# Layer-1 edge pass: the edge-attribute and node-window loads move from the sync queue to the scalar queue

A Trainium2 kernel in raw Bass, reviewed for correctness before it was run.

## The reference

~~~python
import numpy as np
import jax
import jax.numpy as jnp
def _softmax(x, axis=-1):
    return jax.nn.softmax(x, axis=axis)
def _gelu(x):
    return jax.nn.gelu(x, approximate=True)
def _silu(x):
    return jax.nn.silu(x)
def _sigmoid(x):
    return jax.nn.sigmoid(x)
def _layernorm(x, axis=-1, eps=1e-05):
    m = jnp.mean(x, axis=axis, keepdims=True)
    v = jnp.var(x, axis=axis, keepdims=True)
    return (x - m) / jnp.sqrt(v + eps)
def _scatter_add(tgt, idx, src, axis=0):
    return tgt.at[idx].add(src)
def _segment_sum(src, seg, n):
    return jax.ops.segment_sum(src, seg, n)
kernel_name = 'mk_gnn_preln_d2_gnn_r8_c65a3f'
def setup_inputs(seed: int=0):
    np.random.seed(seed)
    _w = jnp.asarray
    def _rec_inputs():
        import jax
        import jax.numpy as jnp
        _gk = jax.random.key(seed)
        x = -0.000202 + 1 * jax.random.normal(jax.random.fold_in(_gk, 1), (12500, 128), jnp.float32)
        _s = jax.random.randint(jax.random.fold_in(_gk, 2), (100000,), 0, 12500, jnp.int32)
        _d = jax.random.randint(jax.random.fold_in(_gk, 3), (100000,), 0, 12500, jnp.int32)
        _loop = jnp.arange(12500, dtype=jnp.int32)
        src = jnp.concatenate([_s, _d, _loop])
        dst = jnp.concatenate([_d, _s, _loop])
        _o = jnp.argsort(dst, stable=True)
        src = src[_o]
        dst = dst[_o]
        edge_attr_128 = -5.16925e-05 + 1.00005 * jax.random.normal(jax.random.fold_in(_gk, 11), (212500, 128), jnp.float32)
        return (x, src, dst, edge_attr_128)
    x, src, dst, edge_attr_128 = _rec_inputs()
    def _L0_gnn_setup():
        import jax, jax.numpy as jnp
        import numpy as np
        N_NODES = 6250
        N_EDGES = 200000
        IN_F = 128
        HEADS = 4
        HEAD_DIM = 32
        NEG_SLOPE = 0.2
        key = jax.random.key(seed)
        k1, k2, k3, k4 = jax.random.split(key, 4)
        x = jax.random.normal(k1, (N_NODES, IN_F), dtype=jnp.float32)
        edge_index = jax.random.randint(k2, (2, N_EDGES), 0, N_NODES, dtype=jnp.int64)
        W = jax.random.normal(k3, (HEADS * HEAD_DIM, IN_F), dtype=jnp.float32) * (1.0 / np.sqrt(IN_F))
        a = jax.random.normal(k4, (HEADS, 2 * HEAD_DIM), dtype=jnp.float32) * (1.0 / np.sqrt(2 * HEAD_DIM))
        return {'x': x, 'edge_index': edge_index, 'W': W, 'a': a}
    _L0_gnn_all = _L0_gnn_setup()
    _L0_gnn_in = {k: v for k, v in _L0_gnn_all.items() if k in ('W', 'a')}
    del _L0_gnn_all
    def _L1_gnn_setup():
        import jax, jax.numpy as jnp
        import numpy as np
        N_NODES = 6250
        N_EDGES = 100000
        HIDDEN = 128
        key = jax.random.key(seed)
        ks = jax.random.split(key, 6)
        h = jax.random.normal(ks[0], (N_NODES, HIDDEN), dtype=jnp.float32)
        edge_indices = jax.random.randint(ks[1], (2, N_EDGES), 0, N_NODES, dtype=jnp.int64)
        edge_attr = jax.random.normal(ks[2], (N_EDGES, HIDDEN), dtype=jnp.float32)
        scale = 1.0 / np.sqrt(3 * HIDDEN)
        W_weight = jax.random.normal(ks[3], (3 * HIDDEN, HIDDEN), dtype=jnp.float32) * scale
        b_weight = jnp.zeros((HIDDEN,), dtype=jnp.float32)
        W_gate = jax.random.normal(ks[4], (3 * HIDDEN, HIDDEN), dtype=jnp.float32) * scale
        b_gate = jnp.zeros((HIDDEN,), dtype=jnp.float32)
        return {'h': h, 'edge_indices': edge_indices, 'edge_attr': edge_attr, 'W_weight': W_weight, 'b_weight': b_weight, 'W_gate': W_gate, 'b_gate': b_gate}
    _L1_gnn_all = _L1_gnn_setup()
    _L1_gnn_in = {k: v for k, v in _L1_gnn_all.items() if k in ('W_weight', 'b_weight', 'W_gate', 'b_gate')}
    del _L1_gnn_all
    return {'x': x, 'src': src, 'dst': dst, 'edge_attr_128': edge_attr_128, 'L0_gnn_W': _L0_gnn_in['W'], 'L0_gnn_a': _L0_gnn_in['a'], 'L1_gnn_W_weight': _L1_gnn_in['W_weight'], 'L1_gnn_b_weight': _L1_gnn_in['b_weight'], 'L1_gnn_W_gate': _L1_gnn_in['W_gate'], 'L1_gnn_b_gate': _L1_gnn_in['b_gate']}
def reference(x, src, dst, edge_attr_128, L0_gnn_W, L0_gnn_a, L1_gnn_W_weight, L1_gnn_b_weight, L1_gnn_W_gate, L1_gnn_b_gate):
    import jax
    import jax.numpy as jnp
    def _L0_gnn_ref(x, edge_index, W, a):
        import jax, jax.numpy as jnp
        import numpy as np
        N_NODES = 6250
        N_EDGES = 200000
        IN_F = 128
        HEADS = 4
        HEAD_DIM = 32
        NEG_SLOPE = 0.2
        N = x.shape[0]
        h = (x @ W.T).reshape(N, HEADS, HEAD_DIM)
        src, dst = (edge_index[0], edge_index[1])
        a_src = a[:, :HEAD_DIM]
        a_dst = a[:, HEAD_DIM:]
        h_src = h[src]
        h_dst = h[dst]
        att = jnp.einsum('ehd,hd->eh', h_src, a_src) + jnp.einsum('ehd,hd->eh', h_dst, a_dst)
        att = jax.nn.leaky_relu(att, negative_slope=NEG_SLOPE)
        msgs = att[..., None] * h_src
        out = jax.ops.segment_sum(msgs, dst, num_segments=N)
        return out.reshape(N, HEADS * HEAD_DIM)
    def _L1_gnn_ref(h, edge_indices, edge_attr, W_weight, b_weight, W_gate, b_gate):
        import jax, jax.numpy as jnp
        import numpy as np
        N_NODES = 6250
        N_EDGES = 100000
        HIDDEN = 128
        row = edge_indices[0]
        col = edge_indices[1]
        edge_input = jnp.concatenate([h[row], h[col], edge_attr], axis=-1)
        messages = jax.nn.relu(edge_input @ W_weight + b_weight)
        gates = jax.nn.sigmoid(edge_input @ W_gate + b_gate)
        messages = messages * gates
        h_new = jax.ops.segment_sum(messages, row, num_segments=h.shape[0])
        return h_new
    edge_index = jnp.stack([src, dst])
    h = jnp.maximum(_layernorm(x, axis=-1), 0.0)
    x = x + _L0_gnn_ref(h, edge_index, L0_gnn_W, L0_gnn_a)
    h = jnp.maximum(_layernorm(x, axis=-1), 0.0)
    x = x + _L1_gnn_ref(h, edge_index, edge_attr_128, L1_gnn_W_weight, L1_gnn_b_weight, L1_gnn_W_gate, L1_gnn_b_gate)
    return x
_drawn_inputs = setup_inputs
def setup_inputs(seed=0):
    import zlib
    import numpy as np
    out = dict(_drawn_inputs(seed))
    spreads = {'L1_gnn_b_weight': (0.0, 0.1), 'L1_gnn_b_gate': (0.0, 0.1)}
    factors = {}
    for name, (base, spread) in spreads.items():
        noise = np.random.default_rng([zlib.crc32(name.encode()), seed]).standard_normal(out[name].shape)
        drawn = base * np.exp(spread * noise) if base else spread * noise
        out[name] = jnp.asarray(drawn.astype(out[name].dtype))
    for name, factor in factors.items():
        out[name] = (out[name] * factor).astype(out[name].dtype)
    return out
~~~

## The kernel before

This version passed the check below.

Parts that the change does not touch are left out, as marked.

~~~python
from contextlib import ExitStack
import concourse.bass as bass
from concourse import mybir
P = 128
F = 128
HEADS, HD = 4, 32
J = 8
GE = J * P
U = 4
V = 8
C = 4
PN = 128
NT = C * PN
TW = F + HEADS
YW = 2 * F + 1
XU = 4
B = 32
NODES_IN_BUCKET = 16
EPS = 1e-5
SLOPE = 0.2
FAR = -8.0
H = P // 2
LOW = 512
MIDDLE = 209 * LOW
ALU = mybir.AluOpType
ACT = mybir.ActivationFunctionType
AX = mybir.AxisListType
# ... lines 28 to 30 left out
def gnn_kernel(nc, x, src, dst, edge_attr, W, a, W_weight, b_weight, W_gate, b_gate, out):
    N, E = x.shape[0], src.shape[0]
    G = -(-E // (GE * U)) * U
    PAD = N + P
    PAD_SRC = -(-N // P) * P
    FULL, REST = E // GE, E % GE
    CH = [(k, min(P, G - k)) for k in range(0, G, P)]
    PADDED = [k for k, (g0, n) in enumerate(CH) if g0 + n > FULL]
    T = -(-N // NT)
    PN_LAST = (N - (T - 1) * NT) // C
    WINDOWS = -(-N // P)
    GU, GV = G // U, G // V
    GC = G + U
    TAIL = (G + 1) * GE - E
    KH = 2 * G + 4
    ZERO = -(-N // GU // 2) * 2
# ... lines 47 to 49 left out
    with ExitStack() as ctx:
        def sb(name, shape, dt=F32):
            return ctx.enter_context(nc.sbuf_tensor(name, shape, dt))
        def sem(name):
            return ctx.enter_context(nc.semaphore(name))
        def sems(name, n):
            return [sem(f"{name}{i}") for i in range(n)]
        def dram(name, shape, dt=F32):
            return nc.dram_tensor(name, shape, dt, kind="Internal").ap()
# ... lines 59 to 135 left out
        sdw = sb("sdw", [P, U, 3 * HEADS], BF16)
        nodes_w = sb("nodes_w", [P, U, 2 * F])
        ea = sb("ea", [P, U, J * F])
        gat = sb("gat", [P, U, J * TW])
        rows = sb("rows", [P, U, J, YW])
# ... lines 141 to 154 left out
        ps = ctx.enter_context(nc.psum_tensor("ps", [P, 8, 512], F32))
# ... lines 156 to 160 left out
        SCORES = F + J * B
# ... lines 162 to 169 left out
        pre = flat_gat[:, 0:2 * J * 2 * F].rearrange("p (r j f) -> p r j f", r=2, j=J)
        sig = ea[:, 0:2, :].rearrange("p r (j f) -> p r j f", j=J)
        by_src = to_node[:].rearrange("p r n -> p (r n)").rearrange("p (s u a n) -> p s u a n", s=U, u=J // 2, a=2)
        def fetched(v):
            return gat[:, v, :] if v < U else rows[:, v - U].rearrange("p j f -> p (j f)")[:, 0:J * TW]
        sums = [xn[:, k % XU, k // XU, :] for k in range(V)]
        table_of = [h % 4 for h in range(2 * V)]
# ... lines 177 to 184 left out
        def prep_real(k, s):
            return ea[:, 2 * k + s, :]
        diag = to_edge[:, 0, 0:4 * P].rearrange("p (c n) -> p c n", c=4)
        same = to_edge[:, 1, 0:2 * P].rearrange("p (h n) -> p h n", h=2)
# ... lines 189 to 207 left out
        a_first, a_second, b_first, b_second = sem("a_first"), sem("a_second"), sem("b_first"), sem("b_second")
        nodes_done = sem("nodes_done")
        past_waits = sem("past_waits")
        pass_dve = sems("pass_dve", 3)
        pass_go, pass_done = sems("pass_go", 3), sems("pass_done", 3)
        rel_up, ids_in = sems("rel_up", 2), sem("ids_in")
        spread_up, to_edge_up = sems("spread_up", 2), sems("to_edge_up", 2)
# ... lines 215 to 222 left out
        equal_ps, earlier_up, places_ps, picked_up, pos_up = (
            sem("equal_ps"), sem("earlier_up"), sem("places_ps"), sem("picked_up"), sem("pos_up"))
        ea_in, bw_in = sems("ea_in", U), sems("bw_in", U)
        ea_tp, ea_t, z1_up, part_up = sem("ea_tp"), sem("ea_t"), sem("z1_up"), sem("part_up")
        dve1, sidx_up = sem("dve1"), sem("sidx_up")
        placed = sems("placed", U)
        all_placed = sem("all_placed")
        rows_in, aw_in = sems("rows_in", U), sems("aw_in", U)
        back_up, near_up, to_node2, to_edge_ps, to_edge2 = sem("back_up"), sem("near_up"), sem("to_node2"), sem("to_edge_ps"), sem("to_edge2")
        z2_up, pre_up, acts, m_up = sem("z2_up"), sem("pre_up"), sem("acts"), sem("m_up")
        sum_up, copied2 = sem("sum_up"), sem("copied2")
        zeroed, added, sums_added = sem("zeroed"), sems("added", 4), sem("sums_added")
        both_in, out_st, both_added = sems("both_in", 6), sems("out_st", 6), sem("both_added")
        late_added = sem("late_added")
        N_PADS, N_CONST = 1 + 2 * len(PADDED), 29 + 2 * len(PADDED)
        N_WEIGHT = 16 * (1 + 2 * HEADS + 6 + 2)
        def used(t):
            return PN_LAST if isinstance(t, int) and t == T - 1 else PN
        def node_rows(table, t):
            return table[bass.ds(t * NT, used(t) * C), :].rearrange("(p c) f -> p (c f)", c=C)
        LAST, LC = 10, N * F // P // 10
        flat_rows = rows[:].rearrange("p s j f -> p (s j f)")
        flat_ea = ea[:].rearrange("p s f -> p (s f)")
        def last_rows(table, k):
            return table[k * (N // LAST):(k + 1) * (N // LAST), :].rearrange("r f -> (r f)").rearrange("(p e) -> p e", p=P)
        def sums_a(k):
            return flat_rows[:, k % 6 * LC:(k % 6 + 1) * LC]
        def sums_b(k):
            return (flat_ea if k % 2 else flat_gat)[:, k % 6 // 2 * LC:(k % 6 // 2 + 1) * LC]
        def sums_c(k):
            at = (to_node, to_edge, msg, xt, t0, hot)[k % 6]
            at = at[:].rearrange({3: "p a b -> p (a b)", 4: "p a b c -> p (a b c)"}[len(at.shape)])
            return (at.bitcast(F32) if k % 6 == 5 else at)[:, 0:LC]
        def sums_d(k):
            at = (srcf, dstf, src_i, pos, key, xn)[k % 6]
            at = at[:].rearrange({3: "p a b -> p (a b)", 4: "p a b c -> p (a b c)"}[len(at.shape)])
            return (at.bitcast(F32) if k % 6 in (2, 4) else at)[:, 0:LC]
        def turned_near(s):
            return ps[:, s % 2, :].bitcast(BF16)[:, 0:4 * P]
        def slot_rounds(s, layer):
            return layer * (T // XU + (1 if s == 0 else 0))
        block = ctx.enter_context(nc.Block())
        @block.sync
        def _(sp):
            sp.wait_ge(consts, N_PADS)
            for k, (g0, n) in enumerate(CH):
                full = max(0, min(n, FULL - g0))
                for s, arr in enumerate((src, dst)):
                    even = full // 16 * 16
                    sp.dma_start(prep_int(k)[0:even, s, :], arr[g0 * GE:(g0 + even) * GE].rearrange(
                        "(g e) -> g e", e=GE)).then_inc(edges_in, 16)
                    if even < full:
                        sp.dma_start(prep_int(k)[even:full, s, :], arr[(g0 + even) * GE:(g0 + full) * GE].rearrange(
                            "(g e) -> g e", e=GE)).then_inc(edges_in, 16)
                    else:
                        sp.sem_inc(edges_in, 16)
                    if REST and g0 <= FULL < g0 + n:
                        sp.dma_start(prep_int(k)[full:full + 1, s, 0:REST],
                                     arr[FULL * GE:E].rearrange("(g e) -> g e", g=1)).then_inc(edges_in, 16)
                    else:
                        sp.sem_inc(edges_in, 16)
            def load_nodes(layer, t, i, s):
                sp.wait_ge(node_xd, layer * T + t + 1)
                sp.wait_ge(node_xn, layer * T + t + 1)
                sp.dma_start(xt[0:used(t), s].rearrange("p c f -> p (c f)"),
                             node_rows(x1 if layer else x, t)).then_inc(x_in[s], 16)
            def nodes(layer):
                with sp.Fori(0, T // XU) as i:
                    for s in range(XU):
                        load_nodes(layer, XU * i + s, i, s)
                load_nodes(layer, T - 1, T // XU, 0)
                if layer == 0:
                    for k in range(LAST):
                        sp.dma_start(last_rows(x1, k), last_rows(x, k)).then_inc(x_copied, 16)
                sp.wait_ge(nodes_done, layer + 1)
            def window_start(g):
                return sp.value_load(win_i[0:1, bass.ds(g, 1)], min_val=0, max_val=N)
            nodes(0)
            for at, n, rows_of, e in ((0, FULL // 2, 2, 0), (FULL // 2, FULL % 2, 1, 0), (FULL // 2, 1, FULL % 2, REST)):
                first = at * 2 * GE + (FULL % 2 * GE if e else 0)
                if e:
                    sp.dma_start(ids[at:at + 1, FULL % 2, 0:e], dst[first:E].rearrange("(g e) -> g e", g=1)).then_inc(
                        ids_in, 16)
                elif n and rows_of:
                    sp.dma_start(ids[at:at + n, 0:rows_of, :], dst[first:first + n * rows_of * GE].rearrange(
                        "(p c e) -> p c e", c=rows_of, e=GE)).then_inc(ids_in, 16)
                else:
                    sp.sem_inc(ids_in, 16)
            passes = sp.value_load(passes_i[0:1, 0, 2:3], min_val=1, max_val=WINDOWS)
            with sp.Fori(0, passes) as w:
                sp.wait_ge(pass_go[0], w + 1)
                sp.sem_inc(past_waits, 1)
                with sp.Fori(0, GU) as i:
                    for table in (late, later, latest):
                        sp.dma_start(table[bass.ds(i * ZERO, ZERO), :].rearrange("(p c) f -> p (c f)", c=2),
                                     zeros[0:ZERO // 2, :]).then_inc(zeroed, 16)
                    for s in range(U):
                        sp.wait_ge(expanded, U * (w * GU + i) + s + 1)
                        sp.sem_inc(past_waits, 1)
                        first = window_start(U * i + s)
                        sp.dma_start(sdw[:, s, :], score_dst[bass.ds(first, P), :]).then_inc(sdw_in[s], 16)
                sp.sem_inc(pass_done[0], 1)
            sp.wait_ge(pass_done[0], 2 * passes + 1)
            sp.sem_inc(past_waits, 1)
            def load_edges(g, s, n):
                whole, part = n // J, n % J
                if n == GE:
                    whole, part = P // 2, J
                last = whole + (P // 2 if n == GE else 1)
                rows_of = edge_attr[bass.ds(g * GE, n), :] if n else None
                if whole:
                    sp.dma_start(ea[0:whole, s, :], rows_of[0:whole * J, :].rearrange(
                        "(p j) f -> p (j f)", j=J)).then_inc(ea_in[s], 16)
                else:
                    sp.sem_inc(ea_in[s], 16)
                if part:
                    sp.dma_start(ea[whole:last, s, 0:part * F], rows_of[whole * J:n, :].rearrange(
                        "(p j) f -> p (j f)", j=part)).then_inc(ea_in[s], 16)
                else:
                    sp.sem_inc(ea_in[s], 16)
            for s in range(U):
                load_edges(s, s, GE)
            nodes(1)
            def load_window(turn, g, s):
                sp.wait_ge(z1_up, 4 * (U * turn + s + 1))
                sp.sem_inc(past_waits, 1)
                first = window_start(g)
                sp.dma_start(nodes_w[:, s, :], table_b[bass.ds(first, P), :]).then_inc(bw_in[s], 16)
            def load_part(turn, g, s, n):
                load_window(turn, g, s)
                load_edges(g, s, n)
            with sp.Fori(0, passes) as w:
                sp.wait_ge(pass_go[1], w + 1)
                sp.sem_inc(past_waits, 1)
                for s in range(U):
                    load_window(w * GU, s, s)
                with sp.Fori(0, GU - 2) as i:
                    for s in range(U):
                        load_part(w * GU + i + 1, U * i + U + s, s, GE)
                for s in range(U):
                    g = G - U + s
                    load_part(w * GU + GU - 1, g, s, GE if g < FULL else REST if g == FULL else 0)
                for s in range(U):
                    sp.wait_ge(z1_up, 4 * (U * (w * GU + GU) + s + 1))
                    sp.sem_inc(past_waits, 1)
                    load_edges(s, s, GE)
                sp.sem_inc(pass_done[1], 1)
            passes2 = sp.value_load(passes_i[0:1, 1, 2:3], min_val=1, max_val=2 * WINDOWS)
            for s in range(U):
                sp.wait_ge(ea_in[s], 32 * (passes * GU + 1))
            sp.sem_inc(past_waits, 1)
            sp.wait_ge(all_placed, 1)
            def load_rows(g, s):
                sp.dma_start(rows[:, s].rearrange("p (a j) f -> p a (j f)", a=2), parts[bass.ds(g * GE, GE), :].rearrange(
                    "(a p j) f -> p a (j f)", a=2, j=J // 2)).then_inc(rows_in[s], 16)
            with sp.Fori(0, passes2) as w:
                sp.wait_ge(pass_go[2], w + 1)
                sp.sem_inc(past_waits, 1)
                with sp.Fori(0, GU) as i:
                    for s in range(U):
                        sp.wait_ge(pre_up, 2 * (U * (w * GU + i) + s + 1))
                        load_rows(U * i + s, s)
                        for side in range(2):
                            first = sp.value_load(win_src_i[0:1, bass.ds(2 * (U * i + s) + side, 1)], min_val=0, max_val=N)
                            sp.dma_start(nodes_w[side * H:(side + 1) * H, s, :], table_a[bass.ds(first, H), :]).then_inc(
                                aw_in[s], 16)
                sp.sem_inc(pass_done[2], 1)
            sp.wait_ge(pass_done[2], 2 * passes2 + 1)
            for k in range(LAST):
                if k >= 6:
                    sp.wait_ge(out_st[k % 6], 16 * (k // 6))
                sp.dma_start(sums_a(k), last_rows(x1, k)).then_inc(both_in[k % 6], 16)
                if k >= 5:
                    sp.wait_ge(both_added, k - 4)
                    sp.dma_start(last_rows(out, k - 5), sums_a(k - 5)).then_inc(out_st[(k - 5) % 6], 16)
            for k in range(LAST - 5, LAST):
                sp.wait_ge(both_added, k + 1)
                sp.dma_start(last_rows(out, k), sums_a(k)).then_inc(out_st[k % 6], 16)
            for k in range(6):
                sp.wait_ge(out_st[k], 16 * len(range(k, LAST, 6)))
        @block.gpsimd
        def _(pool):
# ... lines 405 to 455 left out
            for s in range(XU):
                at = N + P // XU * s
                for table, empty, done in ((score_dst, zeros[:].bitcast(BF16)[0:P // XU, 0:3 * HEADS], t_stored),
                                           (table_b, zeros[0:P // XU, :], t_stored)):
                    pool.dma_start(table[at:at + P // XU, :], empty).then_inc(done[s], 16)
            pool.dma_start(table_a[N:N + P, :], zeros[:]).then_inc(tails, 16)
            pool.dma_start(x1[N:N + P, :], zeros[:, 0:F]).then_inc(tails, 16)
            pool.dma_start(table0[N:N + P, :], zeros[:, 0:TW]).then_inc(tails, 16)
            per = TAIL // 4
            whole = per // 4
            for k in range(4):
                at = E + k * per
                pool.dma_start(parts[at:at + 4 * whole, :].rearrange("(p c) f -> p c f", c=4),
                               tail[0:whole, :, :]).then_inc(placed[k], 16)
                pool.dma_start(parts[at + 4 * whole:at + per, :].rearrange("(p c) f -> p c f", p=1),
                               tail[0:1, 0:per % 4, :]).then_inc(placed[k], 16)
            def store_outs(layer, t, s):
                if layer == 0:
                    pool.wait_ge(scores_up, t + 1)
                    pool.sem_inc(past_waits, 1)
                    pool.dma_start(node_rows(table0, t),
                                   t0[0:used(t), s].rearrange("p c f -> p (c f)")).then_inc(t_stored[s], 16)
                    pool.dma_start(node_rows(score_dst, t),
                                   sd0[0:used(t), s].rearrange("p c k h -> p (c k h)")).then_inc(t_stored[s], 16)
                else:
                    pool.wait_ge(b_second, 2 * t + 4)
                    pool.sem_inc(past_waits, 1)
                    pool.dma_start(node_rows(table_b, t),
                                   ab[0:used(t), s, 1].rearrange("p c f -> p (c f)")).then_inc(t_stored[s], 16)
                    pool.wait_ge(a_second, 2 * t + 4)
                    pool.sem_inc(past_waits, 1)
                    pool.dma_start(node_rows(table_a, t),
                                   ab[0:used(t), s, 0].rearrange("p c f -> p (c f)")).then_inc(t_stored[s], 16)
# ... lines 489 to 500 left out
            pool.wait_ge(windows_known, 1)
            passes = pool.value_load(passes_i[0:1, 0, 2:3], min_val=1, max_val=WINDOWS)
            nc.gpsimd.memset(ids[FULL // 2 // 32 * 32:P], PAD).then_inc(nodes_done, 1)
            with pool.Fori(0, passes) as w:
                with pool.Fori(0, GV) as i:
                    for s in range(V):
                        pool.wait_ge(slot_up, w * G + V * i + s + 1)
                        pool.sem_inc(past_waits, 1)
                        for j in range(J):
                            nc.gpsimd.indirect_dma_start(
                                out=fetched(s)[:, j * TW:(j + 1) * TW], out_offset=None, in_=table0,
                                in_offset=bass.IndirectOffsetOnAxis(ap=sidx[:, s, j:j + 1], axis=0),
                            ).then_inc(gathered[s], 16)
            nodes(1)
            pool.sem_inc(nodes_done, 1)
            with pool.Fori(0, passes) as w:
                with pool.Fori(0, GU) as i:
                    turn = pool.snap(w * GU + i)
                    for s in range(U):
                        q = U * turn + s
                        pool.wait_ge(sidx_up, q + 1)
                        for j in range(J):
                            if j % 2 == 0:
                                pool.wait_ge(part_up, 4 * q + j // 2 + 5)
                                pool.sem_inc(past_waits, 1)
                            nc.gpsimd.indirect_dma_start(
                                out=parts, out_offset=bass.IndirectOffsetOnAxis(ap=sidx[:, s, j:j + 1], axis=0),
# ... lines 528 to 530 left out
            for s in range(U):
                pool.wait_ge(placed[s], 16 * J * GU * passes + 32)
            pool.sem_inc(all_placed, 1)
            passes2 = pool.value_load(passes_i[0:1, 1, 2:3], min_val=1, max_val=2 * WINDOWS)
            pool.wait_ge(zeroed, 48 * GU * passes)
            pool.sem_inc(past_waits, 1)
            for k, empty in enumerate((late[N:N + H, :], late[N + H:N + P, :], later[N:N + P, :], latest[N:N + P, :])):
                pool.dma_start(empty, zeros[0:empty.shape[0], 0:F]).then_inc(added[k], 16)
            with pool.Fori(0, passes2) as w:
                pool.wait_ge(pass_go[2], w + 1)
                pool.sem_inc(past_waits, 1)
                with pool.Fori(0, GV) as i:
                    turn = pool.snap(w * GV + i)
                    for s in range(V):
# ... lines 545 to 548 left out
                        for a in range(2):
                            k = table_of[2 * s + a]
                            pool.wait_ge(added[k], 16 * (table_of.count(k) * turn + table_of[:2 * s + a].count(k)) + 16)
                            pool.sem_inc(past_waits, 1)
                            pool.dma_start((x1, late, later, latest)[k][bass.ds(first[a], H), :], sums[s][a * H:(a + 1) * H, :],
                                           accum_op=ALU.add).then_inc(added[k], 16)
# ... lines 555 to 559 left out
        def _(pe):
# ... lines 561 to 700 left out
            with pe.Fori(0, passes) as w:
                pe.wait_ge(pass_go[0], w + 1)
                pe.sem_inc(past_waits, 1)
                spread_rel(0, 0, 0)
                for s in range(U):
# ... lines 706 to 724 left out
            def turn_edges(s, q, turn):
                pe.wait_ge(ea_in[s], 32 * (turn + 1))
                for h in range(2):
                    pe.wait_ge(ea_t, 2 * q + h + 1)
# ... lines 729 to 732 left out
            def edge_products(s, q, f, i, turn):
                pe.wait_ge(to_edge_up[1], f + 1)
                spread_rel(1, i, s + 1)
                pe.wait_ge(bw_in[s], 16 * (turn + 1))
                pe.wait_ge(ea_t, 2 * q + 4)
                for k in range(4):
                    pe.wait_ge(part_up, 4 * q + k + 1)
                    for j in range(2 * k, 2 * k + 2):
# ... lines 741 to 743 left out
                        mmi = pe.matmul(z, to_edge[:, s % 2, j * P:(j + 1) * P], nodes_w[:, s, :],
                                        start=False, stop=True)
                    mmi.then_inc(z1_up, 1)
            with pe.Fori(0, passes) as w:
                pe.wait_ge(pass_go[1], w + 1)
                pe.sem_inc(past_waits, 1)
                spread_rel(1, 0, 0)
                turn_edges(0, w * G, w * GU)
# ... lines 752 to 792 left out
            def by_src_step(s, q, turn, first):
                if s > 0 or not first:
                    add_sources((s - 1) % U, q - 1, turn if s > 0 else turn - 1)
                turn_over(s, q)
                if s >= 3 or not first:
                    sum_rows((s - 3) % U, q - 3)
            with pe.Fori(0, passes2) as w:
                for s in range(U):
                    by_src_step(s, w * G + s, w * GU, True)
                with pe.Fori(0, GU - 1) as i:
                    turn = pe.snap(w * GU + i + 1)
                    for s in range(U):
                        by_src_step(s, U * turn + s, turn, False)
# ... lines 806 to 809 left out
        def _(act):
# ... lines 811 to 889 left out
            act.wait_ge(x_copied, 16 * LAST)
            act.wait_ge(nodes_done, 1)
            act.wait_ge(windows_known, 2)
            passes = act.value_load(passes_i[0:1, 0, 2:3], min_val=1, max_val=WINDOWS)
            with act.Fori(0, passes) as w:
                act.wait_ge(pass_go[0], w + 1)
                act.sem_inc(past_waits, 1)
                with act.Fori(0, GU) as i:
                    turn = act.snap(w * GU + i)
                    for s in range(U):
                        q = U * turn + s
                        act.sem_inc(past_waits, 1)
                        first = act.value_load(win_i[0:1, bass.ds(U * i + s, 1)], min_val=0, max_val=N)
                        for h in range(2):
                            act.wait_ge(turned_ps, 8 * q + 8)
                            nc.scalar.activation(hot_t[:, s % 2, 4 * h:4 * h + 4, :], turned_b[:, 4 * h:4 * h + 4, :],
                                                 ACT.Copy).then_inc(turned_sb, 1)
                        act.wait_ge(x1_st, 16 * (q + 1))
                        act.sem_inc(past_waits, 1)
                        act.dma_start(x1w[:], x1[bass.ds(first, P), :]).then_inc(x1_in, 16)
                        for h in range(2):
                            act.wait_ge(equal_ps, 2 * q + h + 1)
                            nc.scalar.activation(earlier[:, 4 * h:4 * h + 4, :].rearrange("p j e -> p (j e)"),
                                                 ps[:, 3 + 3 * h, :], ACT.Relu, bias=less_three[:]).then_inc(earlier_up, 1)
                        act.wait_ge(copied0, q + 3)
                        act.dma_start(x1[bass.ds(first, P), :], x1o[:]).then_inc(x1_st, 16)
                act.wait_ge(x1_st, 16 * (w * G + G + 1))
                act.sem_inc(pass_done[0], 1)
            nodes(1)
            def evict_turned(s, q):
                for h in range(2):
                    act.wait_ge(ea_tp, 2 * q + h + 1)
                    nc.scalar.activation(eat[:, s % 2, h, :], ps[:, 2 + h, :], ACT.Copy).then_inc(ea_t, 1)
            def evict_rows(s, q, turn):
                act.wait_ge(placed[s], 16 * J * turn + 32)
                for k in range(4):
                    act.wait_ge(z1_up, 4 * U + 4 * q + k + 1)
                    nc.scalar.activation(rows[:, s, 2 * k:2 * k + 2, 0:2 * F],
                                         ps[:, 4 + k, :].rearrange("p (j f) -> p j f", j=2),
                                         ACT.Copy).then_inc(part_up, 1)
            with act.Fori(0, passes) as w:
                evict_turned(0, w * G)
                with act.Fori(0, GU - 1) as i:
                    turn = act.snap(w * GU + i)
                    for s in range(U):
                        q = U * turn + s
                        evict_turned(s + 1, q + 1)
                        evict_rows(s, q, turn)
                turn = act.snap(w * GU + GU - 1)
                for s in range(U):
                    q = U * turn + s
                    if s < U - 1:
                        evict_turned(s + 1, q + 1)
                    evict_rows(s, q, turn)
            passes2 = act.value_load(passes_i[0:1, 1, 2:3], min_val=1, max_val=2 * WINDOWS)
            def evict_edges(s, q):
                act.wait_ge(to_edge_ps, q + 1)
                act.wait_ge(z2_up, 4 * q + 4)
                nc.scalar.activation(to_edge[:, s % 2, 0:512], turned_near(s), ACT.Copy).then_inc(to_edge2, 1)
            def gate(s, q):
                for h in range(2):
                    act.wait_ge(pre_up, 2 * U + 2 * q + h + 1)
                    nc.scalar.activation(sig[:, s % 2, 4 * h:4 * h + 4, :], pre[:, s % 2, 4 * h:4 * h + 4, F:2 * F],
                                         ACT.Sigmoid).then_inc(acts, 1)
            def evict_sums(s, q):
                act.wait_ge(sum_up, q + 5)
                act.wait_ge(sums_added, q + 1)
                for a in range(2):
                    nc.scalar.activation(sums[s][a * H:(a + 1) * H, :], ps[a * H:(a + 1) * H, 2 + a, 0:F],
                                         ACT.Copy).then_inc(copied2, 1)
            def count_back(s, g, round):
                act.wait_ge(rows_in[s], 16 * round + 16)
                for a in range(2):
                    ins = nc.scalar.activation(back[:, s, 4 * a:4 * a + 4],
                                               rows[:, s, 4 * a:4 * a + 4, 2 * F:2 * F + 1].rearrange("p u o -> p (u o)"),
                                               ACT.Identity, scale=-1.0, bias=win_src[:, bass.ds(2 * g + a, 1)])
                ins.then_inc(back_up, 1)
            def widen(s, q):
                act.wait_ge(sum_up, q + 1)
                nc.scalar.activation(by_src[:, s], near[:, s].rearrange("p a n u -> p u a n"), ACT.Copy).then_inc(near_up, 1)
            def by_src_step(v, q, g, turn, first, last):
                s = v % U
                evict_edges(s, q)
                if v < V - 1 or not last:
                    count_back((s + 1) % U, g + 1, 2 * turn + (v + 1) // U)
                if v > 0 or not first:
                    gate((s - 1) % U, q - 1)
                if v > 1 or not first:
# ... lines 978 to 981 left out
            with act.Fori(0, passes2) as w:
                act.wait_ge(pass_go[2], w + 1)
                act.sem_inc(past_waits, 1)
                count_back(0, 0, w * GU)
                for v in range(V):
                    by_src_step(v, w * G + v, v, w * GV, True, False)
                with act.Fori(0, GV - 2) as i:
                    turn = act.snap(w * GV + i + 1)
                    for v in range(V):
                        by_src_step(v, V * turn + v, V * i + V + v, turn, False, False)
                turn = act.snap(w * GV + GV - 1)
                for v in range(V):
                    by_src_step(v, V * turn + v, G - V + v, turn, False, True)
# ... lines 995 to 997 left out
                for s in range(V - 3, V):
                    evict_sums(s, w * G + G - V + s)
            act.wait_ge(pass_done[2], 2 * passes2 + 1)
            act.sem_inc(past_waits, 1)
            for k in range(LAST):
                if k >= 6:
# ... lines 1004 to 1008 left out
        def _(dve):
# ... lines 1010 to 1012 left out
            dve.sem_inc(digits_up, 1)
            dve.sem_inc(z1_up, 4 * U)
            dve.sem_inc(pre_up, 2 * U)
            dve.sem_inc(z2_up, 8)
# ... lines 1017 to 1021 left out
            for k in range(3):
                dve.sem_inc(pass_done[k], 1)
            step = [0]
            def link(ins):
# ... lines 1026 to 1032 left out
            def passes_of(k, spans, bits):
                link(nc.vector.tensor_reduce(span_max[:, k:k + 1], spans, AX.X, ALU.max))
                link(nc.vector.tensor_copy(passes_i[:, k, 0:1], span_max[:, k:k + 1]))
                link(nc.vector.tensor_scalar(passes_i[:, k, 1:2], passes_i[:, k, 0:1], bits, None,
                                             ALU.arith_shift_right))
                link(nc.vector.tensor_scalar(passes_i[:, k, 2:3], passes_i[:, k, 1:2], 1.0, None, ALU.add))
                dve.sem_inc(windows_known, 1)
            def group_limits():
# ... lines 1041 to 1049 left out
                for c in range(4):
                    link(nc.vector.tensor_scalar(diag[:, c, :], ident[:], ends[:, c:c + 1], None, ALU.mult))
                dve.sem_inc(prep_diag, 1)
            def group_windows():
# ... lines 1054 to 1059 left out
            def keys():
# ... lines 1061 to 1063 left out
                low = prep_low.rearrange("p (g j) -> p g j", j=J)
                link(nc.vector.tensor_scalar(low, src_i[:, 0:G, :], 9, None, ALU.arith_shift_right))
                link(nc.vector.tensor_copy(key[:, 0:G, 0, :], low))
                link(nc.vector.tensor_scalar(low, src_i[:, 0:G, :], 4, B - 1, ALU.arith_shift_right, ALU.bitwise_and))
                link(nc.vector.tensor_copy(key[:, 0:G, 1, :], low))
            def take_stats(layer, t, i, s):
# ... lines 1070 to 1074 left out
                dve.wait_ge(node_dve, n + 1)
                dve.sem_inc(past_waits, 1)
                for c in range(C):
                    ins = nc.vector.bn_aggr(mv[0:PN, s, c, :], stats[0:PN, s, c, :])
# ... lines 1079 to 1139 left out
            def windows(phase, w, done):
                to, to_i, at, step = (win_src, win_src_i, start_src, H) if phase == 2 else (win, win_i, start, P)
                ops = 3 if phase == 2 else 7
                dve.wait_ge(pass_done[phase], done)
                nc.vector.tensor_scalar(to[:], at[:], float(N), None, ALU.min).then_inc(pass_dve[phase], 1)
                if phase < 2:
                    nc.vector.tensor_scalar(win_row[:], start_row[:], float(N), None, ALU.min).then_inc(
                        pass_dve[phase], 1)
                dve.wait_ge(pass_dve[phase], ops * w + (1 if phase == 2 else 2))
                nc.vector.tensor_copy(to_i[:], to[:]).then_inc(pass_dve[phase], 1)
                nc.vector.tensor_scalar(at[:], at[:], float(step), None, ALU.add).then_inc(pass_dve[phase], 1)
                if phase < 2:
                    nc.vector.tensor_scalar(start_row[:], start_row[:], float(step), None, ALU.add).then_inc(
                        pass_dve[phase], 1)
                    for c in range(2):
# ... lines 1155 to 1160 left out
            def relative(phase, of_edges, g, s):
                nc.vector.tensor_scalar(rel[:, s % U, :], of_edges, win[:, bass.ds(g, 1)], None, ALU.subtract).then_inc(
                    rel_up[phase], 1)
            def by_node(to):
# ... lines 1165 to 1259 left out
            def split_run(s, q, w):
# ... lines 1261 to 1266 left out
                dve.wait_ge(run_dve, 3 * q + w + 3)
                nc.vector.tensor_scalar(digits[:, s % 2], run_parts[:], middle[:], None, ALU.subtract).then_inc(
                    digits_up, 1)
                nc.vector.tensor_copy(run[:, 0, :], run[:, J, :]).then_inc(run_dve, 1)
# ... lines 1271 to 1339 left out
            with dve.Fori(0, passes) as w:
# ... lines 1341 to 1343 left out
                by_node(to_edge[:, 0, :]).then_inc(to_edge_up[1], 1)
                dve.wait_ge(nodes_done, 2)
                with dve.Fori(0, GU) as i:
                    turn = dve.snap(w * GU + i)
                    for s in range(U):
# ... lines 1349 to 1352 left out
                        dve.wait_ge(rel_up[1], f + 1)
                        nc.vector.tensor_scalar(above[:], at, 0.0, None, ALU.is_ge).then_inc(dve1, 1)
                        dve.wait_ge(to_edge_up[1], f + 1)
                        nc.vector.tensor_tensor(shift[:], pos[:, bass.ds(g, 1), :].rearrange("p g j -> p (g j)"),
# ... lines 1357 to 1368 left out
                        dve.wait_ge(spread_up[1], f + 2)
                        dve.wait_ge(z1_up, 4 * U + 4 * q)
                        by_node(to_edge[:, (s + 1) % 2, :]).then_inc(to_edge_up[1], 1)
            def compare(s, q, turn):
# ... lines 1373 to 1418 left out
_INS = ["x", "src", "dst", "edge_attr_128", "L0_gnn_W", "L0_gnn_a", "L1_gnn_W_weight", "L1_gnn_b_weight",
        "L1_gnn_W_gate", "L1_gnn_b_gate"]
def kernel(**inputs):
# ... lines 1422 to 1427 left out
    for name in _INS:
        v = _np.ascontiguousarray(inputs[name])
        arrays[f"in_{name}"] = v
        args.append(nc.dram_tensor(f"in_{name}", v.shape, _mybir.dt.from_np(v.dtype), kind="ExternalInput").ap())
    shape = arrays["in_x"].shape
    args.append(nc.dram_tensor("out_x", shape, _mybir.dt.float32, kind="ExternalOutput").ap())
# ... lines 1434 to 1437 left out
~~~

## The change

In the second edge pass, the scalar engine now issues the DMAs that refill `ea` and `nodes_w`, interleaved with its evictions of the transposed attributes and the product rows. A slot is refilled just after `evict_rows` has seen the products that used it, so the refill's wait is normally already met. The sync engine keeps only the first four edge loads and goes on to wait for the pass to end. `load_edges` becomes a shared helper that takes the issuing queue, and the scalar loop is peeled so that the short last group is still loaded with its true length.

~~~diff
--- before.py
+++ after.py
@@ -260,8 +260,24 @@
         def turned_near(s):
             return ps[:, s % 2, :].bitcast(BF16)[:, 0:4 * P]
         def slot_rounds(s, layer):
             return layer * (T // XU + (1 if s == 0 else 0))
+        def load_edges(queue, g, s, n):
+            whole, part = n // J, n % J
+            if n == GE:
+                whole, part = P // 2, J
+            last = whole + (P // 2 if n == GE else 1)
+            rows_of = edge_attr[bass.ds(g * GE, n), :] if n else None
+            if whole:
+                queue.dma_start(ea[0:whole, s, :], rows_of[0:whole * J, :].rearrange(
+                    "(p j) f -> p (j f)", j=J)).then_inc(ea_in[s], 16)
+            else:
+                queue.sem_inc(ea_in[s], 16)
+            if part:
+                queue.dma_start(ea[whole:last, s, 0:part * F], rows_of[whole * J:n, :].rearrange(
+                    "(p j) f -> p (j f)", j=part)).then_inc(ea_in[s], 16)
+            else:
+                queue.sem_inc(ea_in[s], 16)
         block = ctx.enter_context(nc.Block())
         @block.sync
         def _(sp):
             sp.wait_ge(consts, N_PADS)
@@ -323,51 +339,11 @@
                         sp.dma_start(sdw[:, s, :], score_dst[bass.ds(first, P), :]).then_inc(sdw_in[s], 16)
                 sp.sem_inc(pass_done[0], 1)
             sp.wait_ge(pass_done[0], 2 * passes + 1)
             sp.sem_inc(past_waits, 1)
-            def load_edges(g, s, n):
-                whole, part = n // J, n % J
-                if n == GE:
-                    whole, part = P // 2, J
-                last = whole + (P // 2 if n == GE else 1)
-                rows_of = edge_attr[bass.ds(g * GE, n), :] if n else None
-                if whole:
-                    sp.dma_start(ea[0:whole, s, :], rows_of[0:whole * J, :].rearrange(
-                        "(p j) f -> p (j f)", j=J)).then_inc(ea_in[s], 16)
-                else:
-                    sp.sem_inc(ea_in[s], 16)
-                if part:
-                    sp.dma_start(ea[whole:last, s, 0:part * F], rows_of[whole * J:n, :].rearrange(
-                        "(p j) f -> p (j f)", j=part)).then_inc(ea_in[s], 16)
-                else:
-                    sp.sem_inc(ea_in[s], 16)
             for s in range(U):
-                load_edges(s, s, GE)
+                load_edges(sp, s, s, GE)
             nodes(1)
-            def load_window(turn, g, s):
-                sp.wait_ge(z1_up, 4 * (U * turn + s + 1))
-                sp.sem_inc(past_waits, 1)
-                first = window_start(g)
-                sp.dma_start(nodes_w[:, s, :], table_b[bass.ds(first, P), :]).then_inc(bw_in[s], 16)
-            def load_part(turn, g, s, n):
-                load_window(turn, g, s)
-                load_edges(g, s, n)
-            with sp.Fori(0, passes) as w:
-                sp.wait_ge(pass_go[1], w + 1)
-                sp.sem_inc(past_waits, 1)
-                for s in range(U):
-                    load_window(w * GU, s, s)
-                with sp.Fori(0, GU - 2) as i:
-                    for s in range(U):
-                        load_part(w * GU + i + 1, U * i + U + s, s, GE)
-                for s in range(U):
-                    g = G - U + s
-                    load_part(w * GU + GU - 1, g, s, GE if g < FULL else REST if g == FULL else 0)
-                for s in range(U):
-                    sp.wait_ge(z1_up, 4 * (U * (w * GU + GU) + s + 1))
-                    sp.sem_inc(past_waits, 1)
-                    load_edges(s, s, GE)
-                sp.sem_inc(pass_done[1], 1)
             passes2 = sp.value_load(passes_i[0:1, 1, 2:3], min_val=1, max_val=2 * WINDOWS)
             for s in range(U):
                 sp.wait_ge(ea_in[s], 32 * (passes * GU + 1))
             sp.sem_inc(past_waits, 1)
@@ -926,22 +902,45 @@
                     act.wait_ge(z1_up, 4 * U + 4 * q + k + 1)
                     nc.scalar.activation(rows[:, s, 2 * k:2 * k + 2, 0:2 * F],
                                          ps[:, 4 + k, :].rearrange("p (j f) -> p j f", j=2),
                                          ACT.Copy).then_inc(part_up, 1)
+            def load_window(turn, g, s):
+                act.wait_ge(z1_up, 4 * (U * turn + s + 1))
+                act.sem_inc(past_waits, 1)
+                start_node = act.value_load(win_i[0:1, bass.ds(g, 1)], min_val=0, max_val=N)
+                act.dma_start(nodes_w[:, s, :], table_b[bass.ds(start_node, P), :]).then_inc(bw_in[s], 16)
+            act.wait_ge(nodes_done, 2)
             with act.Fori(0, passes) as w:
+                act.wait_ge(pass_go[1], w + 1)
+                act.sem_inc(past_waits, 1)
+                for s in range(U):
+                    load_window(w * GU, s, s)
                 evict_turned(0, w * G)
-                with act.Fori(0, GU - 1) as i:
+                with act.Fori(0, GU - 2) as i:
                     turn = act.snap(w * GU + i)
                     for s in range(U):
                         q = U * turn + s
                         evict_turned(s + 1, q + 1)
                         evict_rows(s, q, turn)
+                        load_window(turn + 1, U * i + U + s, s)
+                        load_edges(act, U * i + U + s, s, GE)
+                turn = act.snap(w * GU + GU - 2)
+                for s in range(U):
+                    q, g = U * turn + s, G - U + s
+                    evict_turned(s + 1, q + 1)
+                    evict_rows(s, q, turn)
+                    load_window(turn + 1, g, s)
+                    load_edges(act, g, s, GE if g < FULL else REST if g == FULL else 0)
                 turn = act.snap(w * GU + GU - 1)
                 for s in range(U):
                     q = U * turn + s
                     if s < U - 1:
                         evict_turned(s + 1, q + 1)
                     evict_rows(s, q, turn)
+                    act.wait_ge(z1_up, 4 * (U * (turn + 1) + s + 1))
+                    act.sem_inc(past_waits, 1)
+                    load_edges(act, s, s, GE)
+                act.sem_inc(pass_done[1], 1)
             passes2 = act.value_load(passes_i[0:1, 1, 2:3], min_val=1, max_val=2 * WINDOWS)
             def evict_edges(s, q):
                 act.wait_ge(to_edge_ps, q + 1)
                 act.wait_ge(z2_up, 4 * q + 4)
~~~

## The check

The check is the build for the chip, then a run in the instruction-level simulator with its race detector on. The run must end, and the outputs must be finite and agree with the reference within bounds. The ways it can end:

A. it passes
B. a data race: two accesses to the same memory (SBUF, PSUM or DRAM) that nothing orders, a PSUM bank conflict among them
C. a semaphore race: a wait that different increments can meet, or an increment or clear that is not ordered with a wait and can change what the wait sees
D. deadlock or hang: instructions wait on each other for ever, whether the build finds the cycle, the simulator stops, or the run times out
E. NaN or inf turns up in an output or on the way
F. wrong values: finite, but they differ from the reference by more than the check allows
G. a read of memory that was never written or still holds another tile's data, or an access out of bounds
H. the build refuses the kernel: no space, an operand or instruction that the hardware rules do not allow, or a check of the builder such as low-precision accumulation
I. the chip stops the program with an error

## The review, before the run

Sizes: E = 212500 and GE = 1024 give FULL = 207, REST = 532, G = 208, GU = 52.

**Trip counts.** Per pass and slot, `bw_in[s]` gets one window load at the start, 50 in `Fori(0, GU - 2)` and one in the peeled turn. That is 52, and PE waits for `16 * (turn + 1)`. `ea_in[s]` gets 32 from SP once, then 50 + 1 + 1 reload = 52 loads of 32 per pass. PE's `32 * (turn + 1)` and SP's `32 * (passes * GU + 1)` both match. In the loop g is `U * i + U + s`, at most 203; the peeled turn covers 204 to 207. Group 207 takes 532 rows: whole = 66, part = 4. Both DMAs are issued and nothing reads past E.

**Reuse of `ea` and `nodes_w`.** PE reads both. `z1_up` starts at 16 from DVE. After `evict_rows(s, q, turn)` ACT has waited for `4 * U + 4 * q + 4`. `load_window(turn + 1, ...)` waits for `4 * (U * (turn + 1) + s + 1)`, the same number, so PE's last matmul on the slot is done. PE transposed that `ea` slot earlier in its in-order stream. The end-of-pass reload has its own equal wait. For w = 0 the first waits are 4 to 16, met by the initial 16.

**Deadlock.** ACT now both feeds PE and drains it. The critical spot is s = 3: `evict_turned(s + 1, q + 1)` needs PE to transpose slot 0 of turn + 1. That load was issued at s = 0 of the same turn, three steps earlier. At pass start all four windows are issued before `evict_turned(0, w * G)`, and slot 0's edges come from SP or the previous reload. `evict_rows` waits on `placed[s]` for the previous turn. Those scatters need `part_up` increments ACT has already made, and no later load. `pass_go[1]` for the next pass needs `pass_done[1]`, which ACT increments once per pass as SP did. `act.wait_ge(nodes_done, 2)` follows ACT's own `nodes(1)`, so Pool's stores do not depend on work behind that wait.

**`table_b` and `win_i`.** `nodes_done` at 2 is the condition SP used before reading `table_b`. ACT waits on `pass_go[1]` before reading `win_i`. It increments `pass_done[1]` after its last read, so DVE's next window update stays ordered.

**Two queues on `ea_in[s]`.** ACT's first increment follows `z1_up` from PE, which had waited for SP's 32, so no early wait can be met by the wrong DMA. Each wait covers both full increments, which the Trainium skill's "DMA: Bandwidth & Descriptors" requires because a partial count does not show that data has landed.

**What SP loses.** SP no longer waits on `pass_go[1]` or `z1_up`, yet it later overwrites `nodes_w` and `rows`. Its wait on all four final `ea_in` values stands behind ACT's final `z1_up` waits, hence behind PE's reads of `nodes_w` and the DMAs PE waited for. `all_placed` covers `rows` and `parts`. The `ea` reload has landed before `rows_in` can rise, and so before ACT writes `sig`.

SP now reads `passes_i[0:1, 1, 2:3]` right after `nodes(1)`. ACT waited for `windows_known` at 2 before pass 0, and SP waited for ACT's `pass_done[0]`, so DVE's write is ordered before that read.

**Build rules.** ACT already issues DMAs at register offsets and loads `win_i` values in pass 0. `load_edges` captures only outer names. Registers on ACT rise by a dozen value loads in the source. SP carried the same code, and Pool and PE loops are of similar weight.

**Values.** Shapes, sources and destinations are unchanged. Partitions the short group does not write keep earlier finite data, as before.

Least trusted: SP's hand-over to pass 2, where ordering on `nodes_w` is now only transitive through ACT's reload DMA. It closes through both `ea_in` and `all_placed`.

A 88%, B 4%, C 2%, D 3%, E 0.5%, F 0.5%, G 0.5%, H 1%, I 0.5%.

Forecast: A

## The result

The version passed the check. It also gave the right result on a Trainium2 chip.

## An earlier try

An earlier version of this change failed with a data race:

~~~text
RaceCondition: Single-core race (core 0)
WRITE(rows) without proper synchronization with prior op READ(rows) that updates t_stored0 to 480, but this WRITE only waited on t_stored0 >= 448. The prior op is SDMA packets on SWDGE queue 0 (qPoolDynamic) engines 0,1,2,3,4,5,6,7,8,9,10,11,12,13 (#1782 on engine 0).
Prior Instruction I-1213 :  PL DMACopy out=[dt.float32@table_a_set+3145728:[[1024, 53], [1, 1024]]] in=[dt.float32@rows_set:[[8224, 53], [1, 1024]]] queue=qPoolDynamic mode=Copy oob_is_err=True cce_op=AluOpType.bypass single_packet=False ant_dge_precooked=False  update:S[t_stored0]+=16
Current Instruction I-4693 : ACT Activation wait:S[z1_up]>=R[Activation_tmp_4690] out=[dt.float32@rows_set:[[8224, 128], [257, 2], [1, 256]]] in=[dt.float32@ps_set+2048:[[4096, 128], [1, 512]], 0, 1, 0] func=ActivationFunctionType.Copy  update:S[part_up]++1
~~~

From that version to this one:

~~~diff
--- before.py
+++ after.py
@@ -902,18 +902,19 @@
                     act.wait_ge(z1_up, 4 * U + 4 * q + k + 1)
                     nc.scalar.activation(rows[:, s, 2 * k:2 * k + 2, 0:2 * F],
                                          ps[:, 4 + k, :].rearrange("p (j f) -> p j f", j=2),
                                          ACT.Copy).then_inc(part_up, 1)
             def load_window(turn, g, s):
                 act.wait_ge(z1_up, 4 * (U * turn + s + 1))
                 act.sem_inc(past_waits, 1)
                 start_node = act.value_load(win_i[0:1, bass.ds(g, 1)], min_val=0, max_val=N)
                 act.dma_start(nodes_w[:, s, :], table_b[bass.ds(start_node, P), :]).then_inc(bw_in[s], 16)
+            act.wait_ge(nodes_done, 2)
             with act.Fori(0, passes) as w:
                 act.wait_ge(pass_go[1], w + 1)
                 act.sem_inc(past_waits, 1)
                 for s in range(U):
                     load_window(w * GU, s, s)
                 evict_turned(0, w * G)
                 with act.Fori(0, GU - 2) as i:
                     turn = act.snap(w * GU + i)
                     for s in range(U):
~~~

## Which parts matter

Each of these was run through the same check:

- the change without its part at lines 327 to 369 (from `def load_edges(g, s, n):`) of the kernel before: failed with a data race ("RaceCondition: Single-core race (core 0) / WRITE(nodes_w) without proper synchronization with prior op WRITE(nodes_w) that updates bw_in0 to 16, but this WRITE only waited on bw_in0 >= 0. Both are SDMA packets (numbered per (queue, engine) ring, over the whole run, in the order their producers registered them): prior is packets on HWDGE queue of Activation (qActDynamicHW) engines 0,1,2,3,4,5,6,7,8,9,10,11,12,13,14,15 (#433 on engine 0); current is packets on HWDGE queue of SP (qSPDynamicHW) engines 0,1,2,3,4,5,6,7,8,9,10,11,12,13,14,15 (#443 on engine 0)")

## Why

**Entry of the scalar engine into pass 1.** The earlier try decides this place. It differs from the passing version by one line, `act.wait_ge(nodes_done, 2)`, and failed with a race on `rows`.

The reported read is Pool's store to `table_a` at element 3145728. At 256 elements a row that is row 12288 = 24 × 512, so it is the last node tile, t = 24. Its 53 partitions equal PN_LAST = 212 / 4. The store reads `rows` memory, and the racing write is an activation into `rows[..., 0:2F]` that increments `part_up`, as `evict_rows` does.

The counts agree. `t_stored[0]` receives 32 from the zero tails, 7 tiles × 32 in layer 0 and 7 × 32 in layer 1, which is 480. A bound of 448 leaves out both stores of tile 24.

In the kernel before, SP's `nodes(1)` ended in `sp.wait_ge(nodes_done, layer + 1)` before any window load. PE needs `bw_in` before its products, and ACT needs `z1_up` before it writes `rows`. ACT was therefore ordered behind Pool's stores through SP. Moving the loads to ACT cut that chain, and the new wait ties it again. Pool raises `nodes_done` to 2 after its own `nodes(1)`; the lines that end that function are left out.

The same wait stands before ACT's first read of `table_b`. The earlier try's report does not name `table_b`.

**One owner for the window loads.** The run that left SP's old loads in place failed with two unordered writes of `nodes_w`, one from SP's queue and one from ACT's, both on `bw_in0`. Removing SP's loop is therefore part of the change's correctness.

**Refill of a slot.** After `evict_rows(s, q, turn)`, ACT has seen `z1_up` at `4 * U + 4 * q + 4`. `load_window` waits for `4 * (U * (turn + 1) + s + 1)`, which is the same number because q = U × turn + s. PE has then finished its products on that slot.

**Progress.** ACT now issues the loads that PE needs before ACT can evict. At s = 3, `evict_turned(s + 1, q + 1)` needs slot 0 of the next turn. PE's `turn_edges` asks there for `ea_in[0]` at 32 × (turn + 2). SP's first load and ACT's turn + 1 loads make exactly that, the last one issued at s = 0 of the same turn. Collecting the four refills after the loop over s would put that load behind the wait that needs it, and by this count ACT and PE would stop (not run).

**Totals.** Each slot gets 1 + 50 + 1 = 52 window loads per pass. `ea` gets SP's one load and then 50 + 1 + 1 = 52 loads per pass, which meets SP's `32 * (passes * GU + 1)`. Peeling one turn lets group 207 load 532 rows. A load of `GE` rows there would run to row 212992, past 212500 (not run).

**Hand-over to pass 2.** SP no longer waits on `z1_up` itself. Its four `ea_in` waits can be met only after ACT's final reloads, and these stand behind ACT's final `z1_up` waits.

**Not settled.** No run isolates the hand-over, the `pass_go[1]` wait, the `pass_done[1]` increment or the peeled turn. How many passes the tested inputs take is not shown, so the second-pass path rests on the counts alone. Most of PE's loop body is left out. Whether the change saves time is not shown.

## On a chip

This version also gave the right result on a Trainium2 chip, so what stays open is mainly other inputs, such as ones that take another number of passes; nothing shown covers these. The `ea_in` waits ask for the full sum of both DMAs, and by the Trainium skill's "DMA: Bandwidth & Descriptors" only the full count shows that the data has landed.

## The review in hindsight

The forecast was right. The deciding steps were the equality of the `load_window` wait with the one already met in `evict_rows`, the s = 3 check ("That load was issued at s = 0 of the same turn, three steps earlier"), and the totals of 52 loads per slot. All three hold when counted again.

There is one real gap. The review says "`nodes_done` at 2 is the condition SP used before reading `table_b`" and gives that wait no other duty. The earlier try shows that it also keeps ACT's first writes of `rows` behind Pool's last layer-1 store. The review never asked what orders `evict_rows` against Pool's reads of `ab`. The lines that place `ab` are left out, so the sharing with `rows` could not be read directly. The question could still be put: which orders passed to ACT only through SP's wait and `bw_in`?

The review ranked SP's hand-over to pass 2 as the least trusted place. The shown failure lay at the other end, where ACT enters pass 1. Its remark that the new wait cannot deadlock because it follows ACT's own `nodes(1)` was correct and useful.

## What to carry to other kernels

When a DMA moves from one engine's queue to another's, list every wait that stood before it on the old engine, and ask which third parties were ordered through it. Here SP's wait on `nodes_done` also protected a buffer that ACT writes, and one restated wait on ACT removed the race. Take the moved loads out of the old issuer: loads of one slot from two queues with no wait that orders them are unordered writes, as those of `nodes_w` were. SP's first `ea` loads could stay, since ACT's refills of `ea` are ordered behind them through PE's `ea_in` wait and `z1_up`. When the engine that drains a pipeline also starts to feed it, count for each of its waits whether the load that the wait needs was issued earlier in its own stream.
